# Pool-engine index handling for the MoE gather and scatter: a three-deep shift of index columns and its nested expert loops replaced by one flat, tile-ordered index table and a single loop

A Trainium2 kernel in raw Bass, reviewed for correctness before it was run.

## The reference

~~~python
import numpy as np
import jax
import jax.numpy as jnp
def _softmax(x, axis=-1):
    return jax.nn.softmax(x, axis=axis)
def _gelu(x):
    return jax.nn.gelu(x, approximate=True)
def _silu(x):
    return jax.nn.silu(x)
def _sigmoid(x):
    return jax.nn.sigmoid(x)
def _layernorm(x, axis=-1, eps=1e-05):
    m = jnp.mean(x, axis=axis, keepdims=True)
    v = jnp.var(x, axis=axis, keepdims=True)
    return (x - m) / jnp.sqrt(v + eps)
def _scatter_add(tgt, idx, src, axis=0):
    return tgt.at[idx].add(src)
def _segment_sum(src, seg, n):
    return jax.ops.segment_sum(src, seg, n)
kernel_name = 'mk_seq_preln_d1_jaxref_r8_cff8ae'
def setup_inputs(seed: int=0):
    np.random.seed(seed)
    _w = jnp.asarray
    def _L0_attn_setup():
        import jax, jax.numpy as jnp
        import numpy as np
        D = 256
        H = 8
        CHUNK = 128
        NORM_GK = 16.0
        EPS = 1e-05
        def _chunked_gla(q, k, v, gk):
            gkc = jnp.cumsum(gk, axis=-2)
            qd = q * jnp.exp(gkc)
            kd = k * jnp.exp(gkc[..., -1:, :] - gkc)
            A = jnp.einsum('bhnid,bhnjd->bhnij', qd, k * jnp.exp(-gkc))
            c = q.shape[-2]
            mask = jnp.tril(jnp.ones((c, c), dtype=bool))
            o_intra = jnp.einsum('bhnij,bhnjv->bhniv', jnp.where(mask, A, 0.0), v)
            decay_last = jnp.exp(gkc[..., -1, :])
            def step(S, inp):
                qd_c, kd_c, v_c, dl = inp
                o1 = jnp.einsum('bhcd,bhdv->bhcv', qd_c, S)
                S = dl[..., :, None] * S + jnp.einsum('bhcd,bhcv->bhdv', kd_c, v_c)
                return (S, o1)
            b, h, n, _, dk = q.shape
            dv = v.shape[-1]
            S0 = jnp.zeros((b, h, dk, dv), q.dtype)
            xs = (jnp.moveaxis(qd, 2, 0), jnp.moveaxis(kd, 2, 0), jnp.moveaxis(v, 2, 0), jnp.moveaxis(decay_last, 2, 0))
            _, o_inter = jax.lax.scan(step, S0, xs)
            o_inter = jnp.moveaxis(o_inter, 0, 2)
            return o_inter + o_intra
        key = jax.random.key(seed)
        ks = jax.random.split(key, 10)
        s = 0.02
        return {'x': jax.random.normal(ks[0], (4, 256, D), jnp.float32), 'Wq': jax.random.normal(ks[1], (D, D // 2), jnp.float32) * s, 'Wk': jax.random.normal(ks[2], (D, D // 2), jnp.float32) * s, 'Wkg1': jax.random.normal(ks[3], (D, 16), jnp.float32) * s, 'Wkg2': jax.random.normal(ks[4], (16, D // 2), jnp.float32) * s, 'bkg2': jnp.zeros((D // 2,), jnp.float32), 'Wv': jax.random.normal(ks[5], (D, D), jnp.float32) * s, 'Wg': jax.random.normal(ks[6], (D, D), jnp.float32) * s, 'bg': jnp.zeros((D,), jnp.float32), 'Wo': jax.random.normal(ks[7], (D, D), jnp.float32) * s}
    _L0_attn_in = _L0_attn_setup()
    def _L0_ffn_setup():
        import jax, jax.numpy as jnp
        import numpy as np
        TOP_P = 0.9
        S, B, H, I, E = (256, 4, 256, 512, 8)
        def _top_p_weights(probs, top_p):
            order = jnp.argsort(-probs, axis=-1)
            sp = jnp.take_along_axis(probs, order, axis=-1)
            cum = jnp.cumsum(sp, axis=-1)
            exceed = cum > top_p
            first_idx = jnp.argmax(exceed, axis=-1)
            first = jnp.arange(probs.shape[-1])[None, :] == first_idx[:, None]
            keep = ~exceed | first
            kept = jnp.where(keep, sp, 0.0)
            t_idx = jnp.arange(probs.shape[0])[:, None]
            return jnp.zeros_like(probs).at[t_idx, order].set(kept)
        key = jax.random.key(seed)
        ks = jax.random.split(key, 5)
        scale = 0.02
        return {'hidden_states': jax.random.normal(ks[0], (S, B, H), dtype=jnp.float32), 'router_w': jax.random.normal(ks[1], (E, H), dtype=jnp.float32) * scale, 'gate_w': jax.random.normal(ks[2], (E, I, H), dtype=jnp.float32) * scale, 'up_w': jax.random.normal(ks[3], (E, I, H), dtype=jnp.float32) * scale, 'down_w': jax.random.normal(ks[4], (E, H, I), dtype=jnp.float32) * scale}
    _L0_ffn_in = _L0_ffn_setup()
    _d = {'L0_attn_x': _L0_attn_in['x'], 'L0_attn_Wq': _L0_attn_in['Wq'], 'L0_attn_Wk': _L0_attn_in['Wk'], 'L0_attn_Wkg1': _L0_attn_in['Wkg1'], 'L0_attn_Wkg2': _L0_attn_in['Wkg2'], 'L0_attn_bkg2': _L0_attn_in['bkg2'], 'L0_attn_Wv': _L0_attn_in['Wv'], 'L0_attn_Wg': _L0_attn_in['Wg'], 'L0_attn_bg': _L0_attn_in['bg'], 'L0_attn_Wo': _L0_attn_in['Wo'], 'L0_ffn_router_w': _L0_ffn_in['router_w'], 'L0_ffn_gate_w': _L0_ffn_in['gate_w'], 'L0_ffn_up_w': _L0_ffn_in['up_w'], 'L0_ffn_down_w': _L0_ffn_in['down_w']}
    _x0 = _d['L0_attn_x']
    _d['L0_attn_x'] = jax.random.normal(jax.random.fold_in(jax.random.key(seed), 1), (2, 1024, 256), dtype=_x0.dtype)
    del _x0
    return _d
def reference(L0_attn_x, L0_attn_Wq, L0_attn_Wk, L0_attn_Wkg1, L0_attn_Wkg2, L0_attn_bkg2, L0_attn_Wv, L0_attn_Wg, L0_attn_bg, L0_attn_Wo, L0_ffn_router_w, L0_ffn_gate_w, L0_ffn_up_w, L0_ffn_down_w):
    def _L0_attn_ref(x, Wq, Wk, Wkg1, Wkg2, bkg2, Wv, Wg, bg, Wo):
        import jax, jax.numpy as jnp
        import numpy as np
        D = 256
        H = 8
        CHUNK = 128
        NORM_GK = 16.0
        EPS = 1e-05
        def _chunked_gla(q, k, v, gk):
            gkc = jnp.cumsum(gk, axis=-2)
            qd = q * jnp.exp(gkc)
            kd = k * jnp.exp(gkc[..., -1:, :] - gkc)
            A = jnp.einsum('bhnid,bhnjd->bhnij', qd, k * jnp.exp(-gkc))
            c = q.shape[-2]
            mask = jnp.tril(jnp.ones((c, c), dtype=bool))
            o_intra = jnp.einsum('bhnij,bhnjv->bhniv', jnp.where(mask, A, 0.0), v)
            decay_last = jnp.exp(gkc[..., -1, :])
            def step(S, inp):
                qd_c, kd_c, v_c, dl = inp
                o1 = jnp.einsum('bhcd,bhdv->bhcv', qd_c, S)
                S = dl[..., :, None] * S + jnp.einsum('bhcd,bhcv->bhdv', kd_c, v_c)
                return (S, o1)
            b, h, n, _, dk = q.shape
            dv = v.shape[-1]
            S0 = jnp.zeros((b, h, dk, dv), q.dtype)
            xs = (jnp.moveaxis(qd, 2, 0), jnp.moveaxis(kd, 2, 0), jnp.moveaxis(v, 2, 0), jnp.moveaxis(decay_last, 2, 0))
            _, o_inter = jax.lax.scan(step, S0, xs)
            o_inter = jnp.moveaxis(o_inter, 0, 2)
            return o_inter + o_intra
        b, T, _ = x.shape
        n = T // CHUNK
        dk = D // 2 // H
        dv = D // H
        scaling = (D // H) ** (-0.5)
        q = x @ Wq
        k = x @ Wk * scaling
        gk = jax.nn.log_sigmoid(x @ Wkg1 @ Wkg2 + bkg2) / NORM_GK
        v = x @ Wv
        g = x @ Wg + bg
        def split(t, hd):
            return t.reshape(b, n, CHUNK, H, hd).transpose(0, 3, 1, 2, 4)
        o = _chunked_gla(split(q, dk), split(k, dk), split(v, dv), split(gk, dk))
        mu = o.mean(-1, keepdims=True)
        var = o.var(-1, keepdims=True)
        o = (o - mu) / jnp.sqrt(var + EPS)
        o = o.transpose(0, 2, 3, 1, 4).reshape(b, T, D)
        o = jax.nn.silu(g) * o
        return o @ Wo
    def _L0_ffn_ref(hidden_states, router_w, gate_w, up_w, down_w):
        import jax, jax.numpy as jnp
        import numpy as np
        TOP_P = 0.9
        S, B, H, I, E = (256, 4, 256, 512, 8)
        def _top_p_weights(probs, top_p):
            order = jnp.argsort(-probs, axis=-1)
            sp = jnp.take_along_axis(probs, order, axis=-1)
            cum = jnp.cumsum(sp, axis=-1)
            exceed = cum > top_p
            first_idx = jnp.argmax(exceed, axis=-1)
            first = jnp.arange(probs.shape[-1])[None, :] == first_idx[:, None]
            keep = ~exceed | first
            kept = jnp.where(keep, sp, 0.0)
            t_idx = jnp.arange(probs.shape[0])[:, None]
            return jnp.zeros_like(probs).at[t_idx, order].set(kept)
        s, b, h = hidden_states.shape
        x = hidden_states.reshape(-1, h)
        probs = jax.nn.softmax(x @ router_w.T, axis=-1)
        w = _top_p_weights(probs, TOP_P)
        out = jnp.zeros_like(x)
        n_exp = router_w.shape[0]
        for e in range(n_exp):
            g = jax.nn.silu(x @ gate_w[e].T)
            u = x @ up_w[e].T
            y = g * u @ down_w[e].T
            out = out + y * w[:, e:e + 1]
        return out.reshape(s, b, h)
    x = L0_attn_x
    x = x + _L0_attn_ref(_layernorm(x, axis=-1), L0_attn_Wq, L0_attn_Wk, L0_attn_Wkg1, L0_attn_Wkg2, L0_attn_bkg2, L0_attn_Wv, L0_attn_Wg, L0_attn_bg, L0_attn_Wo)
    x = x + _L0_ffn_ref(_layernorm(x, axis=-1), L0_ffn_router_w, L0_ffn_gate_w, L0_ffn_up_w, L0_ffn_down_w)
    return x
_drawn_inputs = setup_inputs
def setup_inputs(seed=0):
    import zlib
    import numpy as np
    out = dict(_drawn_inputs(seed))
    spreads = {'L0_attn_bkg2': (0.0, 0.8), 'L0_attn_bg': (0.0, 0.486)}
    factors = {'L0_attn_Wkg1': 8.0,
     'L0_attn_Wkg2': 8.0,
     'L0_ffn_router_w': 8.0,
     'L0_ffn_gate_w': 6.517,
     'L0_ffn_up_w': 6.425,
     'L0_ffn_down_w': 6.435}
    for name, (base, spread) in spreads.items():
        noise = np.random.default_rng([zlib.crc32(name.encode()), seed]).standard_normal(out[name].shape)
        drawn = base * np.exp(spread * noise) if base else spread * noise
        out[name] = jnp.asarray(drawn.astype(out[name].dtype))
    for name, factor in factors.items():
        out[name] = (out[name] * factor).astype(out[name].dtype)
    return out
~~~

## The kernel before

This version passed the check below.

Parts that the change does not touch are left out, as marked.

~~~python
import concourse.bass as bass
from concourse import mybir
from contextlib import ExitStack
def gla_moe_layer(nc, x, Wq, Wk, Wkg1, Wkg2, bkg2, Wv, Wg, bg, Wo, rw, gate_w, up_w, down_w, out):
    F32 = mybir.dt.float32
    ALU = mybir.AluOpType
    ACT = mybir.ActivationFunctionType
    AX = mybir.AxisListType
    P = 128
    NB, T, D = 2, 1024, 256
    NCH = T // P
    H = 8
    DK, DV = 128 // H, D // H
    HALF = D // 2
    KD = D // P
    R = 16
    E = 8
    SCALING = float(DV) ** -0.5
    GK = 1.0 / 16.0
    EPS = 1e-5
    TOP_P = 0.9
    F32R = mybir.dt.float32r
# ... lines 23 to 25 left out
    NT = NB * NCH
    TOK = NB * T
    I = 512
    IC = I // P
    WN = KD * I
    ROW = D + E
    MINT = 2
    rows = nc.dram_tensor("token_rows", (TOK + P, ROW), F32, kind="Internal").ap()
    acc = nc.dram_tensor("token_sums", (TOK + P, D), F32, kind="Internal").ap()
    with ExitStack() as ctx:
        def sb(name, shape, dt=F32):
            return ctx.enter_context(nc.sbuf_tensor(name, shape, dt))
        def sem(name):
            return ctx.enter_context(nc.semaphore(name))
# ... lines 40 to 57 left out
        taken = [0]
        def part(width):
            at = taken[0]
            taken[0] += NB * width
# ... lines 62 to 74 left out
        probs = pe8("probs"); expo = pe8("expo"); lmax = sb("lmax", [P, NT]); lsum = sb("lsum", [P, NT]); lrec = sb("lrec", [P, NT])
        shifted = pe8("shifted"); wts = pe8("wts"); before = sb("before", [P, NT, E]);
        pg = sb("pg", [P, NT, E, E]); pq = sb("pq", [P, NT, E, E]); earlier = sb("earlier", [P, E, E])
        keep = sb("keep", [P, E, NT]); tot = sb("tot", [P, E, NT]); scan = [sb(f"scan{i}", [P, E, NT]) for i in range(2)]
        slot = sb("slot", [P, E, NT]); slot_i = sb("slot_i", [P, E, NT], I32); sb_i = sb("sb_i", [P, E, NT], I32); sa_i = sb("sa_i", [P, E, NT], I32)
        slot_b = sb("slot_b", [P, E * NT]); slot_a = sb("slot_a", [P, E, NT])
        tril = sb("tril", [P, P]); ones = sb("ones", [P, P])
        iota_b = sb("iota_b", [P, P], F16); iota_a = sb("iota_a", [P, NT]); tok_id = sb("tok_id", [P, NT]); dummy = sb("dummy_row", [P, 1])
        hot_a = sb("hot_a", [P, E * NT, NT]); id_a = sb("id_a", [P, E * NT * NT], F16); hot_b = work[:, 0:E * NT * P // 2].bitcast(F16)
        empty = sb("empty", [P, E * NT]); lists = sb("lists", [P, E * NT], U32)
        tiles_i = sb("tiles_i", [P, E], I32); tiles_s = sb("tiles_s", [P, E], I32); tiles_f = [sb(f"tiles_f{i}", [P, E]) for i in range(2)]
        starts = sb("starts", [P, E + 1], I32)
        zrow = sb("zrow", [P, ROW])
        raw = sb("raw", [P, 3 * WN])
        whi = [sb(f"whi{q}", [P, 3 * WN], F32R) for q in range(2)]; wlo = [sb(f"wlo{q}", [P, 3 * WN], F32R) for q in range(2)]
        idx = [sb(f"idx{i}", [P, 1], U32) for i in range(3)]
        izero = sb("izero", [P, 1], U32)
        xg = sb("xg", [P, ROW]); wcur = sb("wcur", [P, E])
        xhi = sb("xhi", [P, KD * P], F32R); xlo = sb("xlo", [P, KD * P], F32R)
        gact = sb("gact", [P, I]); hid = sb("hid", [P, I]); hhi = sb("hhi", [P, I], F32R); hlo = sb("hlo", [P, I], F32R)
        ybuf = sb("ybuf", [P, D])
        pa = [ctx.enter_context(nc.psum_tensor(f"pa{b}", [P, 512], F32)) for b in range(NB)]
        pc = [ctx.enter_context(nc.psum_tensor(f"pc{b}", [P, 512], F32)) for b in range(NB)]
        pde = [ctx.enter_context(nc.psum_tensor(f"pde{b}", [P, 1024], F32)) for b in range(NB)]
        S = {}
        for name in ("x_in w_q w_k w_kg1 w_kg2 w_v w_g w_o w_r const memz "
                     "stats_d mv_d vare_d vare2_d rstd_d xn_d xnT_ps xnT_d qkg_ps g1T_d qkT_d vk_ps vk_d "
                     "zg_ps za_d zr_d ze_d zl_d gneg_d gs_d ge_d gt_d gd_d sg_d cum_ps e1_d e2_d e3_d "
                     "qd_d kn_d kd_d qm_d a_ps am_d so_ps su_d st_d hsum_d hmean_d oc_d osq_d hvar_d hvs_d hrs_d "
                     "on_d og_d ogT_ps ogT_d y_ps x2_d x2_st0 x2_st1 mean2_d ssq2_d rstd2_d x2n_d x2nT_ps x2nT_d lg_ps lg_d out_st "
                     "lmax_d shift_d expo_d lsum_d lrec_d probs_d rank_d before_d wts_d keep_d w_st rows_z pos_ps tot_d scan_d slot_d "
                     "sloti_d slotba_d slotf_d hota_d ida_d hotb_d list_ps empty_d lists_d starts_d xn_st0 xn_st1 "
                     "raw_in whi_d wlo_d gath idxc x_ps xhi_d xlo_d wcur_d g_ps sg_done u_ps hid_d ht_ps hhi_d hlo_d yps yev scat moe_c moe_z pass_").split():
            S[name] = sem(name)
        block = ctx.enter_context(nc.Block())
        pG = pde[0][:, 0:I]; pU = pde[0][:, I:2 * I]; pXT = pa[0]; pHT = pa[1]; pY = pc[0]
        pPos = pde[1][:, 0:P]; pTot = pde[1][:, 512:512 + P]; pList = pc[1]
        @block.sync
        def _(e):
            for b in range(NB):
                for hf in range(2):
                    e.dma_start(xs[:, b, hf * 1024:(hf + 1) * 1024].rearrange("p (n d) -> p n d", d=D),
                                x[b, hf * 512:(hf + 1) * 512].rearrange("(n p) d -> p n d", p=P)).then_inc(S["x_in"], 16)
            def load_expert(ei):
                for m, w in enumerate((gate_w, up_w, down_w)):
                    e.dma_start(raw[:, m * WN:(m + 1) * WN].rearrange("p (c n) -> p c n", c=w.shape[1] // P),
                                w[bass.ds(ei, 1)].rearrange("a (c p) n -> p (a c) n", p=P)).then_inc(S["raw_in"], 16)
            load_expert(0)
            e.wait_ge(S["moe_z"], 1)
            e.dma_start(rows[TOK:TOK + P, :], zrow[:]).then_inc(S["rows_z"], 16)
            e.dma_start(acc[TOK:TOK + P, :], zrow[:, 0:D]).then_inc(S["rows_z"], 16)
            for b in range(NB):
                e.sem_inc(S[f"x2_st{b}"], 16)
                e.sem_inc(S[f"xn_st{b}"], 16)
            with e.Fori(0, NCH) as n:
                for b in range(NB):
                    r0 = b * T + n * P
                    e.wait_ge(S["x2_d"], 2 * n + (b + 1))
                    e.dma_start(acc[bass.ds(r0, P), :], x2[:, b, :]).then_inc(S[f"x2_st{b}"], 16)
                for b in range(NB):
                    r0 = b * T + n * P
                    e.wait_ge(S["x2n_d"], 2 * n + (b + 1))
                    e.dma_start(rows[bass.ds(r0, P), 0:D], x2n[:, b, :]).then_inc(S[f"xn_st{b}"], 16)
            e.wait_ge(S["wts_d"], 1)
            e.dma_start(rows[0:TOK, D:ROW].rearrange("(t p) c -> p t c", p=P), wts[:]).then_inc(S["w_st"], 16)
            with e.Fori(1, E) as ei:
                e.wait_ge(S["wlo_d"], 3 * ei)
                load_expert(ei)
            e.wait_ge(S["starts_d"], 2)
            n_tiles = e.value_load(starts[0:1, E:E + 1], min_val=MINT * E, max_val=NT * E)
            e.wait_ge(S["scat"], 16 * n_tiles + 32)
            e.dma_start(out.rearrange("b t d -> (b t) d"), acc[0:TOK, :]).then_inc(S["out_st"], 16)
            e.wait_ge(S["out_st"], 16)
        @block.gpsimd
        def _(e):
            e.memset(ones_row[:], 1.0).then_inc(S["const"], 1)
            e.memset(minus_half[:], -0.5).then_inc(S["const"], 1)
            e.memset(ident[:], 0.0).then_inc(S["memz"], 1)
            e.memset(upto[:], 1.0).then_inc(S["memz"], 1)
            e.memset(after[:], 1.0).then_inc(S["memz"], 1)
            e.memset(head_rows[:], 1.0).then_inc(S["memz"], 1)
            e.memset(head_block[:], 1.0).then_inc(S["memz"], 1)
            e.memset(st[:], 0.0).then_inc(S["const"], 1)
            e.memset(zrow[:], 0.0).then_inc(S["moe_z"], 1)
            e.memset(ybuf[:], 0.0).then_inc(S["moe_c"], 1)
            e.memset(ones[:], 1.0).then_inc(S["moe_c"], 1)
            e.memset(tril[:], 1.0).then_inc(S["memz"], 1)
            e.memset(earlier[:], 1.0).then_inc(S["memz"], 1)
            e.iota(iota_b[:], pattern=[[1, P]], base=0, channel_multiplier=0, allow_small_or_imprecise_dtypes=True).then_inc(S["moe_c"], 1)
            e.iota(iota_a[:], pattern=[[1, NT]], base=0, channel_multiplier=0, allow_small_or_imprecise_dtypes=True).then_inc(S["moe_c"], 1)
            e.iota(tok_id[:], pattern=[[P, NT]], base=1, channel_multiplier=1, allow_small_or_imprecise_dtypes=True).then_inc(S["moe_c"], 1)
            e.iota(dummy[:], pattern=[[1, 1]], base=TOK + 1, channel_multiplier=1, allow_small_or_imprecise_dtypes=True).then_inc(S["moe_c"], 1)
            e.memset(izero[:], 0).then_inc(S["moe_c"], 1)
            for k in range(3):
                e.iota(idx[k][:].bitcast(I32), pattern=[[1, 1]], base=TOK, channel_multiplier=1).then_inc(S["moe_c"], 1)
            e.wait_ge(S["memz"], 7)
            e.affine_select(out=ident[:], in_=ident[:], compare_op=ALU.not_equal, fill=1.0, base=0,
                            pattern=[[-1, P]], channel_multiplier=1).then_inc(S["const"], 1)
            e.affine_select(out=upto[:], in_=upto[:], compare_op=ALU.is_ge, fill=0.0, base=0,
                            pattern=[[1, P]], channel_multiplier=-1).then_inc(S["const"], 1)
            e.affine_select(out=tril[:], in_=tril[:], compare_op=ALU.is_gt, fill=0.0, base=0,
                            pattern=[[1, P]], channel_multiplier=-1).then_inc(S["moe_c"], 1)
            e.affine_select(out=earlier[:], in_=earlier[:], compare_op=ALU.is_gt, fill=0.0, base=0,
                            pattern=[[1, E], [-1, E]], channel_multiplier=0).then_inc(S["moe_c"], 1)
            e.affine_select(out=after[:], in_=after[:], compare_op=ALU.is_gt, fill=0.0, base=0,
                            pattern=[[-1, P]], channel_multiplier=1).then_inc(S["const"], 1)
            e.affine_select(out=head_rows[:], in_=head_rows[:], compare_op=ALU.is_ge, fill=0.0, base=0,
                            pattern=[[-DK, H]], channel_multiplier=1).then_inc(S["memz"], 1)
            e.affine_select(out=head_block[:], in_=head_block[:], compare_op=ALU.is_ge, fill=0.0, base=0,
                            pattern=[[-DK, H], [0, DV]], channel_multiplier=1).then_inc(S["memz"], 1)
            e.wait_ge(S["memz"], 9)
            e.affine_select(out=head_rows[:], in_=head_rows[:], compare_op=ALU.is_ge, fill=0.0, base=DK - 1,
                            pattern=[[DK, H]], channel_multiplier=-1).then_inc(S["const"], 1)
            e.affine_select(out=head_block[:], in_=head_block[:], compare_op=ALU.is_ge, fill=0.0, base=DK - 1,
                            pattern=[[DK, H], [0, DV]], channel_multiplier=-1).then_inc(S["const"], 1)
            e.wait_ge(S["const"], 8)
            e.wait_ge(S["vare_d"], 1)
# ... lines 192 to 196 left out
                    e.tensor_tensor(qm[:, b, :].rearrange("p (h i) -> p h i", h=H),
                                    qd[:, b, :].unsqueeze(1).broadcast_to([P, H, P]),
                                    head_rows[:].unsqueeze(2).broadcast_to([P, H, P]), ALU.mult).then_inc(S["qm_d"], 1)
                for b in range(NB):
                    v = 2 * n + (b + 1)
                    e.wait_ge(S["oc_d"], v)
                    e.tensor_tensor(osq[:, b, :], oc[:, b, :], oc[:, b, :], ALU.mult).then_inc(S["osq_d"], 1)
                for b in range(NB):
                    v = 2 * n + (b + 1)
                    e.wait_ge(S["hvs_d"], v)
                    e.tensor_tensor(hrs[:, b, :], hvar[:, b, :], minus_half[:, 0:H], ALU.pow).then_inc(S["hrs_d"], 1)
                for b in range(NB):
                    v = 2 * n + (b + 1)
                    e.wait_ge(S["vare2_d"], v)
                    e.tensor_tensor(rstd2[:, b, :], vare2[:, b, :], minus_half[:, 0:1], ALU.pow).then_inc(S["rstd2_d"], 1)
            e.wait_ge(S["moe_c"], 12)
            e.sem_inc(S["yev"], 2)
            e.sem_inc(S["x_ps"], 1)
            e.sem_inc(S["wcur_d"], 1)
            e.wait_ge(S["w_st"], 16)
            e.wait_ge(S["rows_z"], 32)
            for b in range(NB):
                e.wait_ge(S[f"x2_st{b}"], 16 * NCH + 16)
                e.wait_ge(S[f"xn_st{b}"], 16 * NCH + 16)
            e.wait_ge(S["lists_d"], 1)
            e.wait_ge(S["starts_d"], 2)
            def pool_step(i, column, first=False):
                e.wait_ge(S["x_ps"], i + 1)
                e.wait_ge(S["wcur_d"], i + 1)
                if not first:
                    e.wait_ge(S["scat"], 16 * i)
                e.tensor_tensor(idx[2][:], idx[1][:], izero[:], ALU.add).then_inc(S["idxc"], 1)
                e.wait_ge(S["idxc"], 3 * i + 1)
                e.tensor_tensor(idx[1][:], idx[0][:], izero[:], ALU.add).then_inc(S["idxc"], 1)
                e.wait_ge(S["idxc"], 3 * i + 2)
                e.sem_inc(S["pass_"], 1)
                e.tensor_copy(idx[0][:], column).then_inc(S["idxc"], 1)
                e.wait_ge(S["idxc"], 3 * i + 3)
                e.sem_inc(S["pass_"], 1)
                e.indirect_dma_start(out=xg[:], out_offset=None, in_=rows[:, :],
                                     in_offset=bass.IndirectOffsetOnAxis(ap=idx[0][:], axis=0)).then_inc(S["gath"], 16)
                e.wait_ge(S["yev"], i + 1)
                e.sem_inc(S["pass_"], 1)
                e.indirect_dma_start(out=acc[:, :], out_offset=bass.IndirectOffsetOnAxis(ap=idx[2][:], axis=0),
                                     in_=ybuf[:], in_offset=None, compute_op=ALU.add).then_inc(S["scat"], 16)
            pool_step(0, lists[:, 0:1], first=True)
            t1 = e.value_load(starts[0:1, 1:2], min_val=MINT, max_val=NT)
            with e.Fori(1, t1) as i:
                pool_step(i, lists[:, bass.ds(i, 1)])
            with e.Fori(1, E) as ei:
                t0 = e.value_load(starts[0:1, bass.ds(ei, 1)], min_val=0, max_val=NT * E)
                t1 = e.value_load(starts[0:1, bass.ds(ei + 1, 1)], min_val=MINT, max_val=NT * E)
                with e.Fori(t0, t1) as i:
                    column = nc.s_assert_within(ei * NT + i - t0, 0, E * NT - 1)
                    pool_step(i, lists[:, bass.ds(column, 1)])
            n_tiles = e.value_load(starts[0:1, E:E + 1], min_val=MINT * E, max_val=NT * E)
            pool_step(n_tiles, lists[:, 0:1])
            e.wait_ge(S["scat"], 16 * n_tiles + 16)
            e.tensor_tensor(idx[2][:], idx[1][:], izero[:], ALU.add).then_inc(S["idxc"], 1)
            e.wait_ge(S["idxc"], 3 * n_tiles + 4)
            e.wait_ge(S["yev"], n_tiles + 2)
            e.sem_inc(S["pass_"], 1)
            e.indirect_dma_start(out=acc[:, :], out_offset=bass.IndirectOffsetOnAxis(ap=idx[2][:], axis=0),
                                 in_=ybuf[:], in_offset=None, compute_op=ALU.add).then_inc(S["scat"], 16)
        @block.scalar
        def _(e):
            for dst, src, s in ((wq, Wq, "w_q"), (wk, Wk, "w_k"), (wkg1, Wkg1, "w_kg1"), (wv, Wv, "w_v"), (wg, Wg, "w_g"), (wo, Wo, "w_o"), (rw_sb, rw, "w_r")):
                e.dma_start(dst[:], src.rearrange("(k p) n -> p k n", p=P)).then_inc(S[s], 16)
            e.dma_start(wkg2[:], Wkg2).then_inc(S["w_kg2"], 16)
            e.dma_start(bkg2_row[:], bkg2.rearrange("(a n) -> a n", a=1)).then_inc(S["w_kg2"], 16)
            e.dma_start(bg_row[:], bg.rearrange("(a n) -> a n", a=1)).then_inc(S["w_kg2"], 16)
            def split_hi(ei, q):
                for m in range(3):
                    e.wait_ge(S["raw_in"], 48 * ei + 48)
                    e.activation(whi[q][:, m * WN:(m + 1) * WN], raw[:, m * WN:(m + 1) * WN], ACT.Copy).then_inc(S["whi_d"], 1)
            split_hi(0, 0)
            e.preload_act_table_set("natural_log_exp_and_others")
            with e.Fori(0, NCH) as n:
                v = [2 * n + (b + 1) for b in range(NB)]
# ... lines 276 to 308 left out
            e.preload_act_table_set("silu_and_others")
            e.wait_ge(S["x_ps"], 2)
            e.activation(xhi[:], pXT[:, 0:KD * P], ACT.Copy).then_inc(S["xhi_d"], 1)
            e.wait_ge(S["starts_d"], 2)
            def act_tile(i, first):
                if not first:
                    e.wait_ge(S["hid_d"], i)
                e.wait_ge(S["g_ps"], i + 1)
                e.activation(gact[:], pG[:], ACT.Silu).then_inc(S["sg_done"], 1)
                if not first:
                    e.wait_ge(S["ht_ps"], i)
                    e.activation(hhi[:], pHT[:], ACT.Copy).then_inc(S["hhi_d"], 1)
                e.wait_ge(S["x_ps"], i + 3)
                e.activation(xhi[:], pXT[:, 0:KD * P], ACT.Copy).then_inc(S["xhi_d"], 1)
                if not first:
                    sum_out(i)
            def sum_out(i):
                e.wait_ge(S["scat"], 16 * i + 16)
                e.wait_ge(S["yps"], i)
                e.activation(ybuf[:], pY[:, 0:D], ACT.Copy).then_inc(S["yev"], 1)
            def act_pair(pr, first, more):
                for q in range(2):
                    ei = 2 * pr + q
# ... lines 332 to 342 left out
            n_tiles = e.value_load(starts[0:1, E:E + 1], min_val=MINT * E, max_val=NT * E)
            e.wait_ge(S["ht_ps"], n_tiles)
            e.activation(hhi[:], pHT[:], ACT.Copy).then_inc(S["hhi_d"], 1)
            sum_out(n_tiles)
        @block.vector
        def _(e):
# ... lines 349 to 366 left out
            with e.Fori(0, NCH) as n:
# ... lines 368 to 375 left out
                for b in range(NB):
                    e.wait_ge(S["zr_d"], v[b])
                    e.wait_ge(S["zl_d"], v[b])
                    e.tensor_tensor(gneg[:, b, :], zr[:, b, :], zl[:, b, :], ALU.add).then_inc(S["gneg_d"], 1)
                for b in range(NB):
                    e.wait_ge(S["ge_d"], v[b])
                    e.tensor_scalar(gt[:, b, :], ge[:, b, :], 1.0, None, ALU.add).then_inc(S["gt_d"], 1)
                    e.wait_ge(S["gt_d"], v[b])
                    e.reciprocal(gd[:, b, :], gt[:, b, :]).then_inc(S["gd_d"], 1)
# ... lines 385 to 401 left out
                for b in range(NB):
                    e.wait_ge(S["so_ps"], v[b])
                    e.tensor_reduce(hsum[:, b, :], pc[b][:, 0:D].rearrange("p (h v) -> p h v", h=H), AX.X, ALU.add).then_inc(S["hsum_d"], 1)
                    e.tensor_tensor(su[:, b, :], pc[b][:, D:2 * D], head_block[:], ALU.mult).then_inc(S["su_d"], 1)
                    e.wait_ge(S["hsum_d"], v[b])
                    e.tensor_scalar(hmean[:, b, :], hsum[:, b, :], 1.0 / DV, None, ALU.mult).then_inc(S["hmean_d"], 1)
                    e.wait_ge(S["su_d"], v[b])
                    e.scalar_tensor_tensor(st[:, b, :], st[:, b, :], e1[:, b, P - 1:P], su[:, b, :], ALU.mult, ALU.add).then_inc(S["st_d"], 1)
                    e.wait_ge(S["hmean_d"], v[b])
                    e.tensor_tensor(oc[:, b, :].rearrange("p (h v) -> p h v", h=H), pc[b][:, 0:D].rearrange("p (h v) -> p h v", h=H),
                                    hmean[:, b, :].unsqueeze(2).broadcast_to([P, H, DV]), ALU.subtract).then_inc(S["oc_d"], 1)
                hv = [hvar[:, b, :] for b in range(NB)]
                for b in range(NB):
                    e.wait_ge(S["osq_d"], v[b])
                    e.tensor_reduce(hvar[:, b, :], osq[:, b, :].rearrange("p (h v) -> p h v", h=H), AX.X, ALU.add).then_inc(S["hvar_d"], 1)
                    e.wait_ge(S["hvar_d"], v[b])
                    e.tensor_scalar(hvar[:, b, :], hvar[:, b, :], 1.0 / DV, EPS, ALU.mult, ALU.add).then_inc(S["hvs_d"], 1)
                for b in range(NB):
                    e.wait_ge(S["hrs_d"], v[b])
# ... lines 421 to 424 left out
                for b in range(NB):
                    e.wait_ge(S[f"x2_st{b}"], 16 * n + 16)
                    e.wait_ge(S["y_ps"], v[b])
                    e.scalar_tensor_tensor(x2[:, b, :], pc[b][:, 0:D], 1.0, xt[b], ALU.mult, ALU.add, accum_out=sum2[:, b, :]).then_inc(S["x2_d"], 1)
                    e.wait_ge(S["x2_d"], v[b])
                    e.tensor_scalar(negmean2[:, b, :], sum2[:, b, :], -1.0 / D, None, ALU.mult).then_inc(S["mean2_d"], 1)
                for b in range(NB):
                    e.wait_ge(S["ssq2_d"], v[b])
                    e.tensor_scalar(vare2[:, b, :], ssq2[:, b, :], 1.0 / D, EPS, ALU.mult, ALU.add).then_inc(S["vare2_d"], 1)
                for b in range(NB):
                    e.wait_ge(S[f"xn_st{b}"], 16 * n + 16)
                    e.wait_ge(S["rstd2_d"], v[b])
                    e.tensor_scalar(x2n[:, b, :], x2[:, b, :], negmean2[:, b, :], rstd2[:, b, :], ALU.add, ALU.mult).then_inc(S["x2n_d"], 1)
                for b in range(NB):
                    e.wait_ge(S["lg_ps"], v[b])
                    e.tensor_copy(logits[:, b, bass.ds(n * E, E)], pc[b][:, D:D + E]).then_inc(S["lg_d"], 1)
            lg4 = logits[:].rearrange("p b (n c) -> p (b n) c", c=E)
            wide = lambda ap: ap.unsqueeze(2).broadcast_to([P, NT, E])
            e.wait_ge(S["lg_d"], NT)
            e.tensor_reduce(lmax[:], lg4, AX.X, ALU.max).then_inc(S["lmax_d"], 1)
            e.wait_ge(S["lmax_d"], 1)
            e.tensor_tensor(shifted[:], lg4, wide(lmax[:]), ALU.subtract).then_inc(S["shift_d"], 1)
            e.wait_ge(S["expo_d"], 1)
            e.tensor_reduce(lsum[:], expo[:], AX.X, ALU.add).then_inc(S["lsum_d"], 1)
            e.wait_ge(S["lsum_d"], 1)
            e.reciprocal(lrec[:], lsum[:]).then_inc(S["lrec_d"], 1)
            e.wait_ge(S["lrec_d"], 1)
            e.tensor_tensor(probs[:], expo[:], wide(lrec[:]), ALU.mult).then_inc(S["probs_d"], 1)
            e.wait_ge(S["probs_d"], 1)
            e.wait_ge(S["moe_c"], 12)
            mine = probs[:].unsqueeze(3).broadcast_to([P, NT, E, E])
            other = probs[:].unsqueeze(2).broadcast_to([P, NT, E, E])
            e.tensor_tensor(pq[:], other, mine, ALU.is_equal).then_inc(S["rank_d"], 1)
            e.tensor_tensor(pg[:], other, mine, ALU.is_gt).then_inc(S["rank_d"], 1)
            e.wait_ge(S["rank_d"], 1)
            e.tensor_tensor(pq[:], pq[:], earlier[:].unsqueeze(1).broadcast_to([P, NT, E, E]), ALU.mult).then_inc(S["rank_d"], 1)
            e.wait_ge(S["rank_d"], 3)
            e.tensor_tensor(pg[:], pg[:], pq[:], ALU.add).then_inc(S["rank_d"], 1)
            e.wait_ge(S["rank_d"], 4)
            e.tensor_tensor(pg[:], pg[:], other, ALU.mult).then_inc(S["rank_d"], 1)
            e.wait_ge(S["rank_d"], 5)
            e.tensor_reduce(before[:], pg[:], AX.X, ALU.add).then_inc(S["before_d"], 1)
            e.wait_ge(S["before_d"], 1)
            e.tensor_scalar(keep[:].rearrange("p c t -> p t c"), before[:], TOP_P, None, ALU.is_le).then_inc(S["keep_d"], 1)
            e.scalar_tensor_tensor(wts[:], before[:], TOP_P, probs[:], ALU.is_le, ALU.mult).then_inc(S["wts_d"], 1)
            e.wait_ge(S["pos_ps"], 1)
# ... lines 471 to 473 left out
            while k < NT:
                dst = scan[cnt % 2]
                e.tensor_tensor(dst[:, :, k:], src[:, :, k:], src[:, :, :NT - k], ALU.add).then_inc(S["scan_d"], 1)
                e.tensor_copy(dst[:, :, :k], src[:, :, :k]).then_inc(S["scan_d"], 1)
                cnt += 1
# ... lines 479 to 481 left out
            e.tensor_tensor(other_scan[:], src[:], tot[:], ALU.subtract).then_inc(S["slot_d"], 1)
            e.tensor_scalar(tiles_i[:], src[:, :, NT - 1], float(P - 1), None, ALU.add).then_inc(S["slot_d"], 1)
            e.wait_ge(S["slot_d"], 2)
            e.tensor_tensor(slot[:], pPos.rearrange("p (c t) -> p c t", c=E), other_scan[:], ALU.add).then_inc(S["slot_d"], 1)
            e.tensor_scalar(tiles_s[:], tiles_i[:], 7, None, ALU.arith_shift_right).then_inc(S["slot_d"], 1)
            e.wait_ge(S["slot_d"], 4)
            e.scalar_tensor_tensor(slot[:], keep[:], -float(4 * TOK), slot[:], ALU.mult, ALU.add).then_inc(S["slot_d"], 1)
            e.tensor_scalar(tiles_f[0][:], tiles_s[:], float(MINT), None, ALU.max).then_inc(S["slot_d"], 1)
            e.wait_ge(S["slot_d"], 6)
            e.tensor_scalar(slot_i[:], slot[:], float(4 * TOK), None, ALU.add).then_inc(S["sloti_d"], 1)
            src, k, cnt2 = tiles_f[0], 1, 0
            while k < E:
                dst = tiles_f[(cnt2 + 1) % 2]
                e.tensor_tensor(dst[:, k:], src[:, k:], src[:, :E - k], ALU.add).then_inc(S["scan_d"], 1)
                e.tensor_copy(dst[:, :k], src[:, :k]).then_inc(S["scan_d"], 1)
                cnt2 += 1
# ... lines 498 to 502 left out
            e.wait_ge(S["sloti_d"], 1)
            e.tensor_scalar(sb_i[:], slot_i[:], P - 1, None, ALU.bitwise_and).then_inc(S["slotba_d"], 1)
            e.tensor_scalar(sa_i[:], slot_i[:], 7, None, ALU.arith_shift_right).then_inc(S["slotba_d"], 1)
            e.wait_ge(S["slotba_d"], 2)
            e.tensor_copy(slot_b[:], sb_i[:].rearrange("p c t -> p (c t)")).then_inc(S["slotf_d"], 1)
# ... lines 508 to 520 left out
            e.wait_ge(S["empty_d"], 1)
            e.scalar_tensor_tensor(lists[:], pList[:, 0:E * NT], -1.0, empty[:], ALU.add, ALU.add).then_inc(S["lists_d"], 1)
            def vec_x(i):
                e.wait_ge(S["xhi_d"], i + 1)
                e.tensor_tensor(xlo[:], pXT[:, 0:KD * P], xhi[:].bitcast(F32), ALU.subtract).then_inc(S["xlo_d"], 1)
                e.tensor_copy(wcur[:], xg[:, D:ROW]).then_inc(S["wcur_d"], 1)
            def vec_ht(i):
                e.wait_ge(S["hhi_d"], i)
                e.tensor_tensor(hlo[:], pHT[:], hhi[:].bitcast(F32), ALU.subtract).then_inc(S["hlo_d"], 1)
            def vec_tile(ei, i, first):
                if not first:
                    vec_ht(i)
                e.wait_ge(S["wcur_d"], i + 2)
                e.wait_ge(S["sg_done"], i + 1)
                e.wait_ge(S["u_ps"], i + 1)
                e.scalar_tensor_tensor(hid[:], gact[:], wcur[:, bass.ds(ei, 1)], pU[:], ALU.mult, ALU.mult).then_inc(S["hid_d"], 1)
                e.wait_ge(S["hid_d"], i + 1)
                vec_x(i + 1)
            def vec_pair(pr, first, more):
# ... lines 540 to 556 left out
        def _(e):
            def proj(dst, lhs, rhs, done=None):
                for k in range(KD):
                    last = e.matmul(dst, lhs(k), rhs(k), start=(k == 0), stop=(k == KD - 1))
# ... lines 561 to 565 left out
            with e.Fori(0, NCH) as n:
# ... lines 567 to 580 left out
                for b in range(NB):
# ... lines 582 to 586 left out
                    e.matmul(pde[b][:, HALF:HALF + D], xT(0), wg[:, 0, :], start=False, stop=False)
                    e.matmul(pde[b][:, HALF:HALF + D], xT(1), wg[:, 1, :], start=False, stop=True).then_inc(S["zg_ps"], 1)
                for b in range(NB):
                    e.wait_ge(S["gneg_d"], v[b])
                    e.matmul(pde[b][:, 512:512 + P], gneg[:, b, :], upto[:], start=True, stop=True)
                    e.matmul(pde[b][:, 512 + P:512 + P + HALF], after[:], gneg[:, b, :], start=True, stop=True).then_inc(S["cum_ps"], 1)
                for b in range(NB):
                    e.wait_ge(S["qm_d"], v[b])
# ... lines 595 to 611 left out
                    e.wait_ge(S["og_d"], v[b])
                    for k in range(KD):
                        last = e.transpose(pa[b][:, k * P:(k + 1) * P], og[:, b, k * P:(k + 1) * P], ident[:])
                    last.then_inc(S["ogT_ps"], 1)
                for b in range(NB):
                    e.wait_ge(S["ogT_d"], v[b])
                    proj(pc[b][:, 0:D], lambda k: ogT[:, b, k * P:(k + 1) * P], lambda k: wo[:, k, :]).then_inc(S["y_ps"], 1)
                for b in range(NB):
                    e.wait_ge(S["x2n_d"], v[b])
                    for k in range(KD):
                        last = e.transpose(pa[b][:, k * P:(k + 1) * P], x2n[:, b, k * P:(k + 1) * P], ident[:])
                    last.then_inc(S["x2nT_ps"], 1)
                for b in range(NB):
                    e.wait_ge(S["x2nT_d"], v[b])
                    proj(pc[b][:, D:D + E], lambda k: x2nT[:, b, k * P:(k + 1) * P], lambda k: rw_sb[:, k, :]).then_inc(S["lg_ps"], 1)
            e.wait_ge(S["moe_c"], 12)
            e.wait_ge(S["keep_d"], 1)
            kp = keep[:].rearrange("p c t -> p (c t)")
            e.matmul(pPos, tril[:], kp, start=True, stop=True)
            e.matmul(pTot, ones[:], kp, start=True, stop=True).then_inc(S["pos_ps"], 1)
            e.wait_ge(S["ida_d"], 1)
            with e.Fori(0, E) as ei:
                e.wait_ge(S["hotb_d"], ei + 1)
                for t in range(NT):
                    last = e.matmul(pList[:, bass.ds(ei * NT, NT)], hot_b[:, bass.ds(ei * NT * P + t * P, P)],
                                    id_a[:, bass.ds(ei * NT * NT + t * NT, NT)], start=(t == 0), stop=(t == NT - 1))
                last.then_inc(S["list_ps"], 1)
            def products(dst, parts, n, done):
                last = None
                for m, (a, w) in enumerate(parts):
                    last = e.matmul(dst, a, w, start=(m == 0), stop=(m == len(parts) - 1))
                last.then_inc(S[done], 1)
            def x_parts(q, m):
                for k in range(KD):
                    c = slice(k * P, (k + 1) * P)
# ... lines 647 to 649 left out
                    yield xlo[:, c], whi[q][:, w]
            def h_parts(q):
                for k in range(IC):
                    c = slice(k * P, (k + 1) * P)
# ... lines 654 to 656 left out
                    yield hlo[:, c], whi[q][:, w]
            def turn_x(i):
                e.wait_ge(S["gath"], 16 * i + 16)
                for k in range(KD):
                    last = e.transpose(pXT[:, k * P:(k + 1) * P], xg[:, k * P:(k + 1) * P], ident[:])
                last.then_inc(S["x_ps"], 1)
            def turn_h(i):
                e.wait_ge(S["hid_d"], i)
                for k in range(IC):
                    last = e.transpose(pHT[:, k * P:(k + 1) * P], hid[:, k * P:(k + 1) * P], ident[:])
                last.then_inc(S["ht_ps"], 1)
            def down(i, q):
                e.wait_ge(S["hlo_d"], i)
                e.wait_ge(S["yev"], i + 1)
                products(pY[:, 0:D], list(h_parts(q)), D, "yps")
            def pe_tile(i, q, q_before, first):
                e.wait_ge(S["xlo_d"], i + 1)
                if not first:
                    e.wait_ge(S["sg_done"], i)
                products(pG, list(x_parts(q, 0)), I, "g_ps")
                if not first:
# ... lines 678 to 680 left out
                if not first:
                    down(i, q_before)
            def pe_pair(pr, first):
                for q in range(2):
                    ei = 2 * pr + q
                    t0 = e.value_load(starts[0:1, bass.ds(ei, 1)], min_val=0, max_val=NT * E) if not (first and q == 0) else 0
                    t1 = e.value_load(starts[0:1, bass.ds(ei + 1, 1)], min_val=MINT, max_val=NT * E)
                    e.wait_ge(S["wlo_d"], 3 * ei + 3)
                    pe_tile(t0, q, 1 - q, first and q == 0)
                    with e.Fori(t0 + 1, t1) as i:
# ... lines 691 to 699 left out
_INS = ['L0_attn_x', 'L0_attn_Wq', 'L0_attn_Wk', 'L0_attn_Wkg1', 'L0_attn_Wkg2', 'L0_attn_bkg2', 'L0_attn_Wv', 'L0_attn_Wg',
        'L0_attn_bg', 'L0_attn_Wo', 'L0_ffn_router_w', 'L0_ffn_gate_w', 'L0_ffn_up_w', 'L0_ffn_down_w']
def kernel(**inputs):
# ... lines 703 to 708 left out
    for name in _INS:
# ... lines 710 to 714 left out
        args.append(nc.dram_tensor(f"in_{name}_dram", a.shape, _mybir.dt.from_np(a.dtype), kind="ExternalInput").ap())
    args.append(nc.dram_tensor("out_0_dram", (2, 1024, 256), _mybir.dt.float32, kind="ExternalOutput").ap())
# ... lines 717 to 720 left out
~~~

## The change

The change builds a flat table `flat` once, in which column `j + 2` holds the token rows of tile `j` and the first two columns hold dummy rows. Gather `i` then takes column `i + 2` and the lagging scatter `i` takes column `i`. This removes the per-tile shift through `idx[0]`, `idx[1]`, `idx[2]` and the per-expert loops, so the Pool engine runs one loop over all tiles. The gather no longer waits for the previous scatter to finish, which shortens the Pool engine's part of each tile.

~~~diff
--- before.py
+++ after.py
@@ -86,10 +86,9 @@
         starts = sb("starts", [P, E + 1], I32)
         zrow = sb("zrow", [P, ROW])
         raw = sb("raw", [P, 3 * WN])
         whi = [sb(f"whi{q}", [P, 3 * WN], F32R) for q in range(2)]; wlo = [sb(f"wlo{q}", [P, 3 * WN], F32R) for q in range(2)]
-        idx = [sb(f"idx{i}", [P, 1], U32) for i in range(3)]
-        izero = sb("izero", [P, 1], U32)
+        flat = sb("flat", [P, E * NT + 4], U32); idx_g = sb("idx_g", [P, 1], U32); idx_s = sb("idx_s", [P, 1], U32)
         xg = sb("xg", [P, ROW]); wcur = sb("wcur", [P, E])
         xhi = sb("xhi", [P, KD * P], F32R); xlo = sb("xlo", [P, KD * P], F32R)
         gact = sb("gact", [P, I]); hid = sb("hid", [P, I]); hhi = sb("hhi", [P, I], F32R); hlo = sb("hlo", [P, I], F32R)
         ybuf = sb("ybuf", [P, D])
@@ -103,9 +102,9 @@
                      "qd_d kn_d kd_d qm_d a_ps am_d so_ps su_d st_d hsum_d hmean_d oc_d osq_d hvar_d hvs_d hrs_d "
                      "on_d og_d ogT_ps ogT_d y_ps x2_d x2_st0 x2_st1 mean2_d ssq2_d rstd2_d x2n_d x2nT_ps x2nT_d lg_ps lg_d out_st "
                      "lmax_d shift_d expo_d lsum_d lrec_d probs_d rank_d before_d wts_d keep_d w_st rows_z pos_ps tot_d scan_d slot_d "
                      "sloti_d slotba_d slotf_d hota_d ida_d hotb_d list_ps empty_d lists_d starts_d xn_st0 xn_st1 "
-                     "raw_in whi_d wlo_d gath idxc x_ps xhi_d xlo_d wcur_d g_ps sg_done u_ps hid_d ht_ps hhi_d hlo_d yps yev scat moe_c moe_z pass_").split():
+                     "raw_in whi_d wlo_d gath flat_d idxg_d idxs_d x_ps xhi_d xlo_d wcur_d g_ps sg_done u_ps hid_d ht_ps hhi_d hlo_d yps yev scat moe_c moe_z pass_").split():
             S[name] = sem(name)
         block = ctx.enter_context(nc.Block())
         pG = pde[0][:, 0:I]; pU = pde[0][:, I:2 * I]; pXT = pa[0]; pHT = pa[1]; pY = pc[0]
         pPos = pde[1][:, 0:P]; pTot = pde[1][:, 512:512 + P]; pList = pc[1]
@@ -163,11 +162,9 @@
             e.iota(iota_b[:], pattern=[[1, P]], base=0, channel_multiplier=0, allow_small_or_imprecise_dtypes=True).then_inc(S["moe_c"], 1)
             e.iota(iota_a[:], pattern=[[1, NT]], base=0, channel_multiplier=0, allow_small_or_imprecise_dtypes=True).then_inc(S["moe_c"], 1)
             e.iota(tok_id[:], pattern=[[P, NT]], base=1, channel_multiplier=1, allow_small_or_imprecise_dtypes=True).then_inc(S["moe_c"], 1)
             e.iota(dummy[:], pattern=[[1, 1]], base=TOK + 1, channel_multiplier=1, allow_small_or_imprecise_dtypes=True).then_inc(S["moe_c"], 1)
-            e.memset(izero[:], 0).then_inc(S["moe_c"], 1)
-            for k in range(3):
-                e.iota(idx[k][:].bitcast(I32), pattern=[[1, 1]], base=TOK, channel_multiplier=1).then_inc(S["moe_c"], 1)
+            e.iota(flat[:].bitcast(I32), pattern=[[0, E * NT + 4]], base=TOK, channel_multiplier=1).then_inc(S["moe_c"], 1)
             e.wait_ge(S["memz"], 7)
             e.affine_select(out=ident[:], in_=ident[:], compare_op=ALU.not_equal, fill=1.0, base=0,
                             pattern=[[-1, P]], channel_multiplier=1).then_inc(S["const"], 1)
             e.affine_select(out=upto[:], in_=upto[:], compare_op=ALU.is_ge, fill=0.0, base=0,
@@ -208,9 +205,9 @@
                 for b in range(NB):
                     v = 2 * n + (b + 1)
                     e.wait_ge(S["vare2_d"], v)
                     e.tensor_tensor(rstd2[:, b, :], vare2[:, b, :], minus_half[:, 0:1], ALU.pow).then_inc(S["rstd2_d"], 1)
-            e.wait_ge(S["moe_c"], 12)
+            e.wait_ge(S["moe_c"], 9)
             e.sem_inc(S["yev"], 2)
             e.sem_inc(S["x_ps"], 1)
             e.sem_inc(S["wcur_d"], 1)
             e.wait_ge(S["w_st"], 16)
@@ -219,46 +216,38 @@
                 e.wait_ge(S[f"x2_st{b}"], 16 * NCH + 16)
                 e.wait_ge(S[f"xn_st{b}"], 16 * NCH + 16)
             e.wait_ge(S["lists_d"], 1)
             e.wait_ge(S["starts_d"], 2)
-            def pool_step(i, column, first=False):
+            for ei in range(E):
+                t0 = 0 if ei == 0 else e.value_load(starts[0:1, ei:ei + 1], min_val=MINT, max_val=NT * (E - 1))
+                e.tensor_copy(flat[:, bass.ds(t0 + 2, NT)], lists[:, ei * NT:(ei + 1) * NT]).then_inc(S["flat_d"], 1)
+                e.wait_ge(S["flat_d"], ei + 1)
+            def gather(i):
                 e.wait_ge(S["x_ps"], i + 1)
+                e.sem_inc(S["pass_"], 1)
+                e.tensor_copy(idx_g[:], flat[:, bass.ds(i + 2, 1)]).then_inc(S["idxg_d"], 1)
                 e.wait_ge(S["wcur_d"], i + 1)
+                e.wait_ge(S["idxg_d"], i + 1)
+                e.sem_inc(S["pass_"], 1)
+                e.indirect_dma_start(out=xg[:], out_offset=None, in_=rows[:, :],
+                                     in_offset=bass.IndirectOffsetOnAxis(ap=idx_g[:], axis=0)).then_inc(S["gath"], 16)
+            def scatter(i, first=False):
                 if not first:
                     e.wait_ge(S["scat"], 16 * i)
-                e.tensor_tensor(idx[2][:], idx[1][:], izero[:], ALU.add).then_inc(S["idxc"], 1)
-                e.wait_ge(S["idxc"], 3 * i + 1)
-                e.tensor_tensor(idx[1][:], idx[0][:], izero[:], ALU.add).then_inc(S["idxc"], 1)
-                e.wait_ge(S["idxc"], 3 * i + 2)
                 e.sem_inc(S["pass_"], 1)
-                e.tensor_copy(idx[0][:], column).then_inc(S["idxc"], 1)
-                e.wait_ge(S["idxc"], 3 * i + 3)
-                e.sem_inc(S["pass_"], 1)
-                e.indirect_dma_start(out=xg[:], out_offset=None, in_=rows[:, :],
-                                     in_offset=bass.IndirectOffsetOnAxis(ap=idx[0][:], axis=0)).then_inc(S["gath"], 16)
+                e.tensor_copy(idx_s[:], flat[:, bass.ds(i, 1)]).then_inc(S["idxs_d"], 1)
+                e.wait_ge(S["idxs_d"], i + 1)
                 e.wait_ge(S["yev"], i + 1)
                 e.sem_inc(S["pass_"], 1)
-                e.indirect_dma_start(out=acc[:, :], out_offset=bass.IndirectOffsetOnAxis(ap=idx[2][:], axis=0),
+                e.indirect_dma_start(out=acc[:, :], out_offset=bass.IndirectOffsetOnAxis(ap=idx_s[:], axis=0),
                                      in_=ybuf[:], in_offset=None, compute_op=ALU.add).then_inc(S["scat"], 16)
-            pool_step(0, lists[:, 0:1], first=True)
-            t1 = e.value_load(starts[0:1, 1:2], min_val=MINT, max_val=NT)
-            with e.Fori(1, t1) as i:
-                pool_step(i, lists[:, bass.ds(i, 1)])
-            with e.Fori(1, E) as ei:
-                t0 = e.value_load(starts[0:1, bass.ds(ei, 1)], min_val=0, max_val=NT * E)
-                t1 = e.value_load(starts[0:1, bass.ds(ei + 1, 1)], min_val=MINT, max_val=NT * E)
-                with e.Fori(t0, t1) as i:
-                    column = nc.s_assert_within(ei * NT + i - t0, 0, E * NT - 1)
-                    pool_step(i, lists[:, bass.ds(column, 1)])
+            gather(0)
+            scatter(0, first=True)
             n_tiles = e.value_load(starts[0:1, E:E + 1], min_val=MINT * E, max_val=NT * E)
-            pool_step(n_tiles, lists[:, 0:1])
-            e.wait_ge(S["scat"], 16 * n_tiles + 16)
-            e.tensor_tensor(idx[2][:], idx[1][:], izero[:], ALU.add).then_inc(S["idxc"], 1)
-            e.wait_ge(S["idxc"], 3 * n_tiles + 4)
-            e.wait_ge(S["yev"], n_tiles + 2)
-            e.sem_inc(S["pass_"], 1)
-            e.indirect_dma_start(out=acc[:, :], out_offset=bass.IndirectOffsetOnAxis(ap=idx[2][:], axis=0),
-                                 in_=ybuf[:], in_offset=None, compute_op=ALU.add).then_inc(S["scat"], 16)
+            with e.Fori(1, n_tiles + 1) as i:
+                gather(i)
+                scatter(i)
+            scatter(n_tiles + 1)
         @block.scalar
         def _(e):
             for dst, src, s in ((wq, Wq, "w_q"), (wk, Wk, "w_k"), (wkg1, Wkg1, "w_kg1"), (wv, Wv, "w_v"), (wg, Wg, "w_g"), (wo, Wo, "w_o"), (rw_sb, rw, "w_r")):
                 e.dma_start(dst[:], src.rearrange("(k p) n -> p k n", p=P)).then_inc(S[s], 16)
@@ -450,9 +439,9 @@
             e.reciprocal(lrec[:], lsum[:]).then_inc(S["lrec_d"], 1)
             e.wait_ge(S["lrec_d"], 1)
             e.tensor_tensor(probs[:], expo[:], wide(lrec[:]), ALU.mult).then_inc(S["probs_d"], 1)
             e.wait_ge(S["probs_d"], 1)
-            e.wait_ge(S["moe_c"], 12)
+            e.wait_ge(S["moe_c"], 9)
             mine = probs[:].unsqueeze(3).broadcast_to([P, NT, E, E])
             other = probs[:].unsqueeze(2).broadcast_to([P, NT, E, E])
             e.tensor_tensor(pq[:], other, mine, ALU.is_equal).then_inc(S["rank_d"], 1)
             e.tensor_tensor(pg[:], other, mine, ALU.is_gt).then_inc(S["rank_d"], 1)
@@ -623,9 +612,9 @@
                     last.then_inc(S["x2nT_ps"], 1)
                 for b in range(NB):
                     e.wait_ge(S["x2nT_d"], v[b])
                     proj(pc[b][:, D:D + E], lambda k: x2nT[:, b, k * P:(k + 1) * P], lambda k: rw_sb[:, k, :]).then_inc(S["lg_ps"], 1)
-            e.wait_ge(S["moe_c"], 12)
+            e.wait_ge(S["moe_c"], 9)
             e.wait_ge(S["keep_d"], 1)
             kp = keep[:].rearrange("p c t -> p (c t)")
             e.matmul(pPos, tril[:], kp, start=True, stop=True)
             e.matmul(pTot, ones[:], kp, start=True, stop=True).then_inc(S["pos_ps"], 1)
~~~

## The check

The check is the build for the chip, then a run in the instruction-level simulator with its race detector on. The run must end, and the outputs must be finite and agree with the reference within bounds. The ways it can end:

A. it passes
B. a data race: two accesses to the same memory (SBUF, PSUM or DRAM) that nothing orders, a PSUM bank conflict among them
C. a semaphore race: a wait that different increments can meet, or an increment or clear that is not ordered with a wait and can change what the wait sees
D. deadlock or hang: instructions wait on each other for ever, whether the build finds the cycle, the simulator stops, or the run times out
E. NaN or inf turns up in an output or on the way
F. wrong values: finite, but they differ from the reference by more than the check allows
G. a read of memory that was never written or still holds another tile's data, or an access out of bounds
H. the build refuses the kernel: no space, an operand or instruction that the hardware rules do not allow, or a check of the builder such as low-precision accumulation
I. the chip stops the program with an error

## The review, before the run

**Table construction.** The `iota` with `pattern=[[0, E * NT + 4]]` fills all 132 columns with `TOK + p`, so no column is read unwritten. The expert copies go to `bass.ds(t0 + 2, NT)` in ascending order. Each later expert starts right after the previous one's tiles, at most 16 tiles on, so it overwrites only the unused tail. The largest `t0` is 112, and 112 + 2 + 16 = 130, which fits in 132. Each copy is followed by `e.wait_ge(S["flat_d"], ei + 1)`, so the overlapping writes are ordered. The initial fill is covered by `e.wait_ge(S["moe_c"], 9)`. `lists` and `starts` are covered by the waits on `lists_d` and `starts_d`.

**Which column serves which tile.** Scatter `i` adds the result of tile `i - 2`, because `yev` starts at 2 and `sum_out(1)` delivers tile 0. Tile 0 sits in column 2, so scatters 0 and 1 add the zeroed `ybuf` to the dummy rows. The last scatter, `n_tiles + 1`, uses the column of tile `n_tiles - 1`.

The extra gather reads column `n_tiles + 2`. That is either an empty slot of expert 7 or an untouched `TOK + p`. Both point at rows zeroed under `rows_z`. At 128 tiles the highest column read is 130.

**`moe_c`.** The four removed increments (`izero` and three `idx`) become one, so 12 becomes 9: `ybuf`, `ones`, three wide iotas, `dummy`, `flat`, `tril`, `earlier`. All three visible waits were changed. They ask for the full total, so no subset can satisfy them.

**`idx_g`.** It is rewritten after `x_ps >= i + 1`. With the initial increment, that means `turn_x(i - 1)` has run, and it waited for `gath >= 16 * i`. The previous gather has therefore finished reading the indices. The new gather waits on `idxg_d >= i + 1`, and there is one increment per call.

**`xg`.** The gather overwrites it after `x_ps >= i + 1` (TensorE transpose done) and `wcur_d >= i + 1` (VectorE copy of the weights done). Both waits still precede the DMA.

**`idx_s` and `ybuf`.** The rewrite of `idx_s` follows `scat >= 16 * i`, so all earlier scatters are complete. Accumulating DMAs into `acc` therefore stay serial, as the Trainium skill's page "DMA: Bandwidth & Descriptors" requires. `ybuf` is refilled only in `sum_out(i)`, after `scat >= 16 * i + 16`.

**The dropped ordering.** Gather `i` can now overlap scatter `i - 1`. The first touches `rows`, `xg` and `idx_g`; the second touches `ybuf`, `acc` and `idx_s`. They increment different semaphores. Everyone who needs scatter completion still waits on `scat` directly.

**Deadlock.** The Pool order is still gather, scatter, gather, scatter, with one wait moved later. No new cycle is possible. Scatters number `n_tiles + 2`, matching the sync engine's `16 * n_tiles + 32`. Gathers number `n_tiles + 1`, as before.

**Same-engine Pool hazards.** Every write of `flat`, `idx_g` or `idx_s` is followed by a semaphore wait before its reader.

**Numerics.** Indices stay below 2176, exact through an fp32 copy. The expert arithmetic is unchanged. Scatter rows stay unique within a DMA, because dummy rows differ by partition.

**Build.** SBUF grows by about 520 bytes per partition. The semaphore list goes from 122 to 124. Seven unrolled `value_load` results are used as dynamic destination offsets, with bounds that match the data (2 to 112).

The place that deserves the least trust is that unrolled block: Pool writes at a register offset, and register use grows. The offset form is already used for a VectorE output (`logits`) and for Pool inputs, and the range closes statically. A missed `moe_c` threshold in an omitted line would hang, but the engines that use those constants already wait in visible lines.

Chances: A 0.89, B 0.03, C 0.01, D 0.02, E 0.005, F 0.015, G 0.01, H 0.015, I 0.005.

Forecast: A

## The result

The version passed the check.

## Which parts matter

Each of these was run through the same check:

- the change without its part at lines 454 to 627 (from `e.wait_ge(S["moe_c"], 12)`) of the kernel before: deadlocked ("DeadlockException: Deadlock detected! / simulate(): machine quiescent with 18 timeline(s) still parked — deadlock: /   core 0 I-108: parked on SemWait { wait: SyncWait { sync_type: semaphore, id: 180, ant_name: Some("wts_d"), wait_mode: sem_ge_imm, wait_value: Some(1), wait_reg: None }, receive_overhead_ns: 0 }")

## Why

**The constant count.** Before the change Pool raised `moe_c` twelve times: `ybuf`, `ones`, three wide iotas, `dummy`, `izero`, three `idx` columns, and the `tril` and `earlier` selects. The change drops `izero` and the `idx` columns and adds one iota for `flat`, so the total is nine. Each of the three waits shown now reads `e.wait_ge(S["moe_c"], 9)`.

The run with the part at lines 454 to 627 left out decides this point. It keeps 12 as the threshold on VectorE and TensorE while only nine increments exist, and it deadlocked. The tool names a wait on `wts_d` for 1.

In code order, the sync engine reaches `e.wait_ge(S["wts_d"], 1)` after its store loop. VectorE reaches the `moe_c` wait before the instruction that raises `wts_d`. VectorE can therefore never produce the increment that sync needs. This is a starved wait rather than a cycle. The message prints one of 18 parked timelines, so VectorE's position is read from the code.

**Column arithmetic.** Table column `j + 2` holds tile `j`. `gather(i)` reads `bass.ds(i + 2, 1)` and `scatter(i)` reads `bass.ds(i, 1)`. Pool first raises `yev` by 2, and `sum_out(1)` raises it to 3 with tile 0 in `ybuf`. `scatter(2)` waits for 3 and uses column 2, which is tile 0. An offset of 1 in either place would add results to another tile's rows (not run).

**Table overlap.** Each expert copies all 16 columns although it may own fewer. Ascending order, with `e.wait_ge(S["flat_d"], ei + 1)` after each copy, lets the next expert replace the unused tail. Descending order would let an earlier expert's tail overwrite a later expert's first tiles (not run). The last copy ends at column 112 + 2 + 16 = 130 at most, of 132.

**Reuse of the index columns.** Pool starts `x_ps` at 1, so `e.wait_ge(S["x_ps"], i + 1)` means `turn_x(i - 1)` has run. That call waited for `gath` to reach 16 * i, so the previous gather has finished with `idx_g`. For `idx_s`, `e.wait_ge(S["scat"], 16 * i)` shows that every earlier scatter is complete. These waits also leave at most one gather on `gath` and one scatter on `scat` at a time, so no increment of a later DMA can stand in for an earlier one.

**The new overlap.** `gather(i)` no longer waits for scatter `i - 1`. The gather reads `rows` and `idx_g` and writes `xg`. The scatter reads `ybuf` and `idx_s` and updates `acc`. They share no tensor of the kernel. With one shared index column the overlap would have been a race (not run).

**Order of the pair.** The loop issues `gather(i)` before `scatter(i)`. For `i` of at least 2, `scatter(i)` needs `sum_out(i - 1)`. ScalarE reaches that only after `x_ps` is at least `i + 2`, hence after `turn_x(i)`, which waits for gather `i`. Swapping the two calls would make Pool wait for work behind its own next instruction (not run).

**Totals.** There are `n_tiles + 2` scatters, which meets sync's `16 * n_tiles + 32`.

**Not settled.** No run isolates the table, the index columns or the new overlap; for these only the full pass and the code speak. No timing is shown. The pass covers the tile counts of the inputs that were run; the extreme counts are closed only by arithmetic.

## On a chip

A gather can now be outstanding on the Pool queue together with the previous scatter, and the Trainium skill's page "Debugging Trainium Hangs" lists too many descriptors for the SBUF carveout on that queue as a cause of hangs. Whether two such indirect DMAs stay within the carveout, and whether the overlap gains time, rests on nothing shown.

## The review in hindsight

The forecast was right. The step that the extra run bears on is the recount "so 12 becomes 9" with each producer named, together with the remark that the waits ask for the full total. The run that kept 12 on VectorE and TensorE deadlocked, which shows that this count carried real weight.

The column check, from `yev` starting at 2 to tile 0 in column 2, and the reuse checks for `idx_g` and `idx_s` are each closed by a quoted wait or a number.

One step is thinner than the rest. "No new cycle is possible" rests on the order of calls and one moved wait. It does not follow the chain from `scatter(i)` through `sum_out(i - 1)` and `turn_x(i)` back to `gather(i)`. The conclusion holds, but that chain is what makes the gather-first order necessary.

## What to carry to other kernels

When setup instructions that raise a shared semaphore are removed or merged, recount the producers by name and update every wait on every engine; a threshold left at the old total starves its engine, and the tool may report a different semaphore further down the chain. When a shift register of indices becomes a table, work one tile through the initial credits to its column. When a wait is dropped so that two DMAs can overlap, list what each reads and writes and check that each completion semaphore still has one DMA in flight, or that its waits ask for the full total of those in flight.
